# A change to a kernel

A Trainium2 kernel in raw Bass. Each change is traced through the code before it is run; then its result is given, and at the end why.

## The inputs

From the reference program:

~~~python
kernel_name = 'mk_xattn_ffn_d1_seqx_r8_694b48'
~~~

The reference program's inputs, by name, type and shape:

~~~text
x: float32 [8, 256, 128]
ctx_2048: float32 [8, 512, 256]
L0_xattn_w_qkv: float32 [384, 128]
L0_xattn_w_proj: float32 [128, 128]
L0_xattn_b_proj: float32 [128]
L0_ffn_conf_w: float32 [8, 128]
L0_ffn_conf_b: float32 [8]
L0_ffn_gate_w: float32 [8, 512, 128]
L0_ffn_up_w: float32 [8, 512, 128]
L0_ffn_down_w: float32 [8, 128, 512]
L0_ffn_wealth: float32 [8]
~~~

## The kernel

This version passes the check below.

~~~python
from contextlib import ExitStack
import numpy as np
import concourse.bass as bass
from concourse import mybir
F32 = mybir.dt.float32
F32R = mybir.dt.float32r
I32 = mybir.dt.int32
ALU = mybir.AluOpType
ACT = mybir.ActivationFunctionType
AX = mybir.AxisListType
P = 128
B, N, C = 8, 256, 128
NC_ = 512
HEADS, D = 16, 8
QT = N // P
CT = NC_ // P
KT = CT + QT
KEYS = KT * P
TILES = B * QT
G = 4
T = HEADS // G
QUADS = B * T
ROWS = 32
SPLIT = 3 * D
SCALE = float(D) ** -0.5
EPS = 1e-5
E, I = 8, 512
IC = I // P
BANK = 512
def layernorm(vec, act, src, dst, stats, aggr, rstd, done):
    stats_in, aggr_in, std_in, rstd_in, norm_out = done
    def vector_stats():
        for i in range(TILES):
            vec.bn_stats(stats[:, i, :], src[:, i, :])\
               .then_inc(stats_in, 1)
        for i in range(TILES):
            vec.wait_ge(stats_in, i + 1)
            vec.bn_aggr(aggr[:, i, :], stats[:, i, :]).then_inc(aggr_in, 1)
    def scalar_std(eps):
        act.wait_ge(aggr_in, TILES)
        act.activation(rstd[:, 0, :], aggr[:, :, 1], ACT.Sqrt, bias=eps, scale=1.0).then_inc(std_in, 1)
    def vector_norm(i, first=False):
        if first:
            vec.wait_ge(std_in, 1)
            vec.reciprocal(rstd[:, 1, :], rstd[:, 0, :]).then_inc(rstd_in, 1)
            vec.wait_ge(rstd_in, 1)
        vec.tensor_scalar(dst[:, i, :], src[:, i, :], aggr[:, i, 0:1], rstd[:, 1, i:i + 1],
                          ALU.subtract, ALU.mult).then_inc(norm_out, 1)
    return vector_stats, scalar_std, vector_norm
def project(nc, m, d):
    with ExitStack() as ctx:
        sem = lambda name: ctx.enter_context(nc.semaphore(name))
        x_in, w_in = sem("x_in"), sem("w_in")
        ident_zero, ident_done, const_done = sem("ident_zero"), sem("ident_done"), sem("const_done")
        ln = [sem(n) for n in ("ln1_stats", "ln1_aggr", "ln1_std", "ln1_rstd", "ln1_norm")]
        xt_filled, xt_copied = sem("xt_filled"), sem("xt_copied")
        qkv_filled, qkv_copied = sem("qkv_filled"), sem("qkv_copied")
        bias_filled, bias_copied = sem("bias_filled"), sem("bias_copied")
        stats = ctx.enter_context(nc.sbuf_tensor("ln1_stats_sb", [P, TILES, 6], F32))
        aggr = ctx.enter_context(nc.sbuf_tensor("ln1_aggr_sb", [P, TILES, 2], F32))
        rstd = ctx.enter_context(nc.sbuf_tensor("ln1_rstd_sb", [P, 2, TILES], F32))
        xn = ctx.enter_context(nc.sbuf_tensor("xn", [P, TILES, C], F32))
        xnT = ctx.enter_context(nc.sbuf_tensor("xnT", [P, 2, P], F32))
        wqkv = ctx.enter_context(nc.sbuf_tensor("wqkv", [P, 3 * C], F32))
        xt_ps = [ctx.enter_context(nc.psum_tensor(f"xt_ps{i}", [P, BANK], F32)) for i in range(2)]
        qkv_ps = [ctx.enter_context(nc.psum_tensor(f"qkv_ps{i}", [P, BANK], F32)) for i in range(2)]
        block = ctx.enter_context(nc.Block())
        @block.sync
        def _(sp):
            sp.dma_start(m.x[:], d["x"].rearrange("b (t p) c -> p (b t) c", p=P)).then_inc(x_in, 16)
            sp.dma_start(wqkv[:], d["w_qkvT"]).then_inc(w_in, 16)
            sp.dma_start(m.wproj[:], d["w_projT"]).then_inc(w_in, 16)
            sp.dma_start(m.bproj[:], d["b_proj"].rearrange("(a c) -> a c", a=1)).then_inc(w_in, 16)
            for b in range(B):
                sp.dma_start(m.context[:, b * CT:(b + 1) * CT, :],
                             d["ctx"][b].rearrange("(t p) f -> p t f", p=P)).then_inc(m.context_in[b], 16)
            for w, src in ((m.gate, "gateT"), (m.up, "upT")):
                sp.dma_start(w[:], d[src].rearrange("e p i -> p e i")).then_inc(m.gate_up_in, 16)
        @block.gpsimd
        def _(pool):
            pool.memset(m.ident[:], 0.0).then_inc(ident_zero, 1)
            pool.memset(m.ones[:], 1.0).then_inc(const_done, 1)
            pool.memset(m.eps[:], EPS).then_inc(const_done, 1)
            pool.wait_ge(ident_zero, 1)
            pool.affine_select(out=m.ident[:], in_=m.ident[:], compare_op=ALU.not_equal, fill=1.0, base=0,
                               pattern=[[-1, P]], channel_multiplier=1).then_inc(ident_done, 1)
            pool.wait_ge(ident_done, 1)
            pool.tensor_copy(m.ident_r[:], m.ident[:]).then_inc(ident_done, 1)
            pool.memset(m.key_rows[:, :, :, :, SPLIT:SPLIT + 2].bitcast(F32), 1.0).then_inc(const_done, 1)
            pool.memset(m.key_rows[:, :, :, :, SPLIT + 2:ROWS].bitcast(F32), 0.0).then_inc(const_done, 1)
            pool.memset(m.query_rows[:, :, :, :, SPLIT:ROWS].bitcast(F32), 0.0).then_inc(const_done, 1)
            pool.memset(m.value_cols[:, :, :, :, D:D + 1], 1.0).then_inc(const_done, 1)
            pool.memset(m.value_cols[:, :, :, :, D + 1:ROWS], 0.0).then_inc(const_done, 1)
        @block.vector
        def _(vec):
            vector_stats, _, vector_norm = layernorm(vec, None, m.x, xn, stats, aggr, rstd, ln)
            vec.wait_ge(x_in, 16)
            vector_stats()
            vector_norm(0, first=True)
            vector_norm(1)
            vec.wait_ge(bias_filled, 1)
            vec.tensor_copy(m.bias[:], xt_ps[0][:, 0:C]).then_inc(bias_copied, 1)
            for i in range(TILES):
                if i + 2 < TILES:
                    vector_norm(i + 2)
                vec.wait_ge(xt_filled, i + 1)
                if i >= 2:
                    vec.wait_ge(qkv_filled, i - 1)
                vec.tensor_copy(xnT[:, i % 2, :], xt_ps[i % 2][:, 0:P]).then_inc(xt_copied, 1)
            vec.wait_ge(bias_copied, 1)
            vec.tensor_tensor(m.x[:], m.x[:], m.bias[:].unsqueeze(1).to_broadcast([P, TILES, C]), ALU.add)
        @block.scalar
        def _(act):
            _, scalar_std, _ = layernorm(None, act, m.x, xn, stats, aggr, rstd, ln)
            act.wait_ge(const_done, 2)
            scalar_std(m.eps[:])
            for i in range(TILES):
                act.wait_ge(qkv_filled, i + 1)
                act.activation(m.qkv[:, i, 0:C], qkv_ps[i % 2][:, 0:C], ACT.Copy, scale=SCALE)
                act.activation(m.qkv[:, i, C:3 * C], qkv_ps[i % 2][:, C:3 * C], ACT.Copy).then_inc(qkv_copied, 1)
        @block.tensor
        def _(pe):
            pe.wait_ge(w_in, 48)
            pe.wait_ge(const_done, 1)
            pe.matmul(xt_ps[0][:, 0:C], m.ones[0:1, :], m.bproj[0:1, :], start=True, stop=True).then_inc(bias_filled, 1)
            pe.wait_ge(ident_done, 1)
            for i in range(TILES + 1):
                if i < TILES:
                    pe.wait_ge(ln[4], i + 1)
                    if i == 0:
                        pe.wait_ge(bias_copied, 1)
                    if i >= 2:
                        pe.wait_ge(xt_copied, i - 1)
                    pe.transpose(xt_ps[i % 2][:, 0:P], xn[:, i, :], m.ident[:]).then_inc(xt_filled, 1)
                if i >= 1:
                    j = i - 1
                    pe.wait_ge(xt_copied, j + 1)
                    if j >= 2:
                        pe.wait_ge(qkv_copied, j - 1)
                    pe.matmul(qkv_ps[j % 2][:, 0:3 * C], xnT[:, j % 2, :], wqkv[:], start=True, stop=True)\
                      .then_inc(qkv_filled, 1)
UNIT_BANKS = 2
UNITS = KT
MAXES = 3 * G
EARLY = 3 * MAXES // 4
SHIFT_SLOT, OUT_SLOT, ATTN_SLOT, KEYS_SLOT, QUERIES_SLOT = 2, 3, 4, 4, 5
PV_SLOTS = [(), (0,), (1,), (2,), (3, 4), (5,)]
def attend(nc, m, d):
    with ExitStack() as ctx:
        sem = lambda name: ctx.enter_context(nc.semaphore(name))
        high_ready = sem("high_ready")
        rows_ready = sem("rows_ready")
        values_ready = sem("values_ready")
        keys_filled, keys_copied = sem("keys_filled"), sem("keys_copied")
        plain_copied = sem("plain_copied")
        max_filled, max_done = sem("max_filled"), sem("max_done")
        negmax_ready = sem("negmax_ready")
        shifted_filled, shifted_copied = sem("shifted_filled"), sem("shifted_copied")
        exp_filled, exp_done = sem("exp_filled"), sem("exp_done")
        pv_filled, pv_copied = sem("pv_filled"), sem("pv_copied")
        out_filled, out_done = sem("out_filled"), sem("out_done")
        attnT_filled, attnT_copied = sem("attnT_filled"), sem("attnT_copied")
        proj_filled, proj_done = sem("proj_filled"), sem("proj_done")
        blocks_zero = sem("blocks_zero")
        chain = sem("chain")
        rsum_ready = sem("rsum_ready")
        max_part = ctx.enter_context(nc.sbuf_tensor("max_part", [P, 2, G, 2, QT], F32))
        rowmax = ctx.enter_context(nc.sbuf_tensor("rowmax", [P, 2, G, QT], F32))
        plain = [ctx.enter_context(nc.sbuf_tensor(f"plain{i}", [P, G, N], F32R)) for i in range(2)]
        shifted = [ctx.enter_context(nc.sbuf_tensor(f"shifted{i}", [P, G, N], F32R)) for i in range(2)]
        probs = [ctx.enter_context(nc.sbuf_tensor(f"probs{i}", [P, KT, G, N], F32)) for i in range(2)]
        pv_sb = ctx.enter_context(nc.sbuf_tensor("pv_sb", [P, N], F32))
        rsum = ctx.enter_context(nc.sbuf_tensor("rsum", [P, 2, QT, G, 1], F32))
        attn = ctx.enter_context(nc.sbuf_tensor("attn", [P, QT, C], F32))
        attnT = ctx.enter_context(nc.sbuf_tensor("attnT", [P, QT, P], F32))
        exp_ps = [ctx.enter_context(nc.psum_tensor(f"exp_ps{i}", [P, UNIT_BANKS * BANK], F32)) for i in range(2)]
        max_ps = [ctx.enter_context(nc.psum_tensor(f"max_ps{i}", [P, BANK], F32)) for i in range(2)]
        pv_ps = ctx.enter_context(nc.psum_tensor("pv_ps", [P, BANK], F32))
        shared_ps = ctx.enter_context(nc.psum_tensor("shared_ps", [P, BANK], F32))
        shared_r = shared_ps[:].bitcast(F32R)
        block = ctx.enter_context(nc.Block())
        def steps(engine, step):
            for s in range(3):
                step(Step(0, s))
            with engine.Fori(0, B - 2) as b:
                for r in range(3, T + 3):
                    step(Step(b, r))
            for b in range(B - 2, B):
                for r in range(3, T + 3):
                    step(Step(b, r))
        class Step:
            def __init__(self, b, r):
                self.b, self.r, self.s = b, r, b * T + r
                inner = not isinstance(b, int)
                self.transposes = inner or self.s + 3 < QUADS
                self.early_maxes = inner or self.s + 2 < QUADS
                self.maxes = inner or self.s + 1 < QUADS
                self.scores = inner or self.s < QUADS
                self.product = inner or 1 <= self.s <= QUADS
                self.output = inner or 2 <= self.s < QUADS + 2
                self.transpose_out = r == T + 1
                self.project = r == T + 2
        @block.gpsimd
        def _(pool):
            heads = lambda ap: ap.rearrange("p k (g d) -> p k g d", d=D)
            def fill_rows(b, t, values):
                cols = lambda first: slice(first + G * D * t, first + G * D * (t + 1))
                ctx_k = heads(m.context[:, bass.ts(b, CT), cols(0)])
                own_k = heads(m.qkv[:, bass.ts(b, QT), cols(C)])
                own_q = heads(m.qkv[:, bass.ts(b, QT), cols(0)])
                kr, qr = m.key_rows[:, t], m.query_rows[:, t]
                for src, dst in ((ctx_k, kr[:, 0:CT]), (own_k, kr[:, CT:KT])):
                    pool.tensor_copy(dst[:, :, :, 0:D], src).then_inc(high_ready, 1)
                    pool.tensor_copy(dst[:, :, :, 2 * D:3 * D], src).then_inc(high_ready, 1)
                pool.tensor_copy(qr[:, :, :, 0:D], own_q).then_inc(high_ready, 1)
                pool.tensor_copy(qr[:, :, :, D:2 * D], own_q).then_inc(high_ready, 1)
                values()
                pool.tensor_tensor(kr[:, 0:CT, :, D:2 * D], ctx_k, kr[:, 0:CT, :, 0:D], ALU.subtract)\
                    .then_inc(rows_ready, 1)
                pool.tensor_tensor(kr[:, CT:KT, :, D:2 * D], own_k, kr[:, CT:KT, :, 0:D], ALU.subtract)\
                    .then_inc(rows_ready, 1)
                pool.tensor_tensor(qr[:, :, :, 2 * D:3 * D], own_q, qr[:, :, :, 0:D], ALU.subtract)\
                    .then_inc(rows_ready, 1)
            def fill_values(b, t):
                cols = lambda first: slice(first + G * D * t, first + G * D * (t + 1))
                pool.tensor_copy(m.value_cols[:, t, 0:CT, :, 0:D], heads(m.context[:, bass.ts(b, CT), cols(C)]))\
                    .then_inc(values_ready, 1)
                pool.tensor_copy(m.value_cols[:, t, CT:KT, :, 0:D], heads(m.qkv[:, bass.ts(b, QT), cols(2 * C)]))\
                    .then_inc(values_ready, 1)
            for half in plain + shifted:
                pool.memset(half[:].bitcast(F32), 0.0).then_inc(blocks_zero, 1)
            for b in range(B):
                pool.wait_ge(m.context_in[b], 16)
            def fill_quad(b, t):
                s = b * T + t
                def values():
                    if not (isinstance(b, int) and t == 0):
                        if not isinstance(b, int):
                            pool.wait_ge(pv_filled, s - T)
                        pool.wait_ge(high_ready, s * 6 + 6)
                        fill_values(b if t else b - 1, (t - 1) % T)
                    else:
                        pool.wait_ge(high_ready, 6)
                fill_rows(b, t, values)
            for t in range(T):
                fill_quad(0, t)
            with pool.Fori(1, B) as b:
                for t in range(T):
                    pool.wait_ge(shifted_filled, b * T + (t - T + 1))
                    fill_quad(b, t)
            pool.wait_ge(pv_filled, QUADS - T)
            fill_values(B - 1, T - 1)
        @block.scalar
        def _(act):
            def copy_keys(s, t, half):
                act.wait_ge(keys_filled, s * 2 + (half + 1))
                cols = slice(half * BANK, min((half + 1) * BANK, KEYS))
                act.activation(m.keys[:, t, cols], shared_r[:, 0:cols.stop - cols.start], ACT.Copy)\
                   .then_inc(keys_copied, 1)
                for g in range(G if half else 0):
                    rows = slice(ROWS * g, ROWS * g + SPLIT)
                    act.activation(plain[t % 2][rows, g, :], shared_r[rows, N:2 * N], ACT.Copy)\
                       .then_inc(plain_copied, 1)
            def copy_shifted(s, parity):
                act.wait_ge(shifted_filled, s + 1)
                for g in range(G):
                    rows = slice(ROWS * g, ROWS * (g + 1))
                    act.activation(shifted[parity][rows, g, :], shared_r[rows, 0:N], ACT.Copy)\
                       .then_inc(shifted_copied, 1)
            def step(g):
                b, r, s = g.b, g.r, g.s
                for u in range(UNITS):
                    if u == SHIFT_SLOT and g.maxes:
                        copy_shifted(s + 1, (r + 1) % 2)
                    if u == ATTN_SLOT and g.transpose_out:
                        act.wait_ge(attnT_filled, b + 1)
                        act.activation(attnT[:], shared_ps[:, 0:QT * P].rearrange("p (q n) -> p q n", n=P), ACT.Copy)\
                           .then_inc(attnT_copied, 1)
                    if u == KEYS_SLOT and g.transposes:
                        copy_keys(s + 3, (r + 3) % T, 0)
                    if u == QUERIES_SLOT and g.transposes:
                        copy_keys(s + 3, (r + 3) % T, 1)
                    if g.scores:
                        if u == 0 and (g.output or r >= 2):
                            act.wait_ge(pv_filled, s - 1)
                        act.wait_ge(exp_filled, s * UNITS + (u + 1))
                        act.activation(probs[r % 2][:, u], exp_ps[u % 2][:].rearrange("p (g n) -> p g n", n=N),
                                       ACT.Exp).then_inc(exp_done, 1)
                    if u == 0 and g.output:
                        act.wait_ge(pv_filled, s - 1)
                        if r > 2:
                            act.wait_ge(out_filled, s - 2)
                        act.activation(pv_sb[:], pv_ps[:, 0:N], ACT.Copy).then_inc(pv_copied, 1)
            act.wait_ge(blocks_zero, 4)
            for q in range(2):
                copy_keys(q, q, 0)
                copy_keys(q, q, 1)
            copy_shifted(0, 0)
            copy_keys(2, 2, 0)
            copy_keys(2, 2, 1)
            steps(act, step)
        @block.vector
        def _(vec):
            def reduce_unit(s, w, par):
                g, part = divmod(w, 3)
                vec.wait_ge(max_filled, s * MAXES + (w + 1))
                if part < 2:
                    out, bank = max_part[:, par, g, 0, part:part + 1], max_ps[w % 2][:]
                else:
                    out, bank = max_part[:, par, g, 1, :], max_ps[w % 2][:].rearrange("p (q n) -> p q n", n=N)
                vec.reduce_max(out, bank, axis=AX.X).then_inc(max_done, 1)
            def negate_max(s, t, par):
                slot = lambda n: m.query_rows[:, t, :, :, n].rearrange("p q g -> p g q")
                vec.wait_ge(max_done, s * MAXES + MAXES)
                vec.tensor_tensor(rowmax[:, par], max_part[:, par, :, 0], max_part[:, par, :, 1], ALU.max)\
                   .then_inc(chain, 1)
                vec.wait_ge(chain, s * 2 + 1)
                vec.tensor_scalar(slot(SPLIT), rowmax[:, par], -1.0, None, ALU.mult).then_inc(chain, 1)
                vec.wait_ge(chain, s * 2 + 2)
                vec.scalar_tensor_tensor(slot(SPLIT + 1), rowmax[:, par], -1.0, slot(SPLIT), ALU.mult, ALU.subtract)\
                   .then_inc(negmax_ready, 1)
            def normalize(g):
                t, par = (g.r - 2) % T, g.r % 2
                quad_out = shared_ps[:, 0:QT * P].rearrange("p (q g k) -> p q g k", q=QT, g=G)
                vec.wait_ge(out_filled, g.s - 1)
                vec.reciprocal(rsum[:, par], quad_out[:, :, :, D:D + 1]).then_inc(rsum_ready, 1)
                vec.wait_ge(rsum_ready, g.s - 1)
                if g.project:
                    vec.wait_ge(attnT_filled, g.b + 1)
                vec.tensor_tensor(attn[:, :, G * D * t:G * D * (t + 1)].rearrange("p q (g k) -> p q g k", g=G),
                                  quad_out[:, :, :, 0:D], rsum[:, par].to_broadcast([P, QT, G, D]), ALU.mult)\
                   .then_inc(out_done, 1)
            def step(g):
                b, r, s = g.b, g.r, g.s
                if g.maxes:
                    reduce_unit(s + 1, EARLY, (r + 1) % 2)
                if g.project:
                    vec.wait_ge(proj_filled, b + 1)
                    vec.tensor_tensor(m.x[:, bass.ts(b, QT), :],
                                      shared_ps[:, 0:QT * C].rearrange("p (q c) -> p q c", c=C),
                                      m.x[:, bass.ts(b, QT), :], ALU.add).then_inc(proj_done, 1)
                if g.maxes:
                    for w in range(EARLY + 1, MAXES):
                        reduce_unit(s + 1, w, (r + 1) % 2)
                    negate_max(s + 1, (r + 1) % T, (r + 1) % 2)
                for w in range(EARLY):
                    if g.early_maxes:
                        reduce_unit(s + 2, w, r % 2)
                    if w == EARLY // 3 and g.output:
                        normalize(g)
            for w in range(MAXES):
                reduce_unit(0, w, 0)
            negate_max(0, 0, 0)
            for w in range(EARLY):
                reduce_unit(1, w, 1)
            steps(vec, step)
        @block.tensor
        def _(pe):
            def transpose_rows(s, t, half):
                if half == 0:
                    pe.wait_ge(rows_ready, s * 3 + 3)
                else:
                    pe.wait_ge(keys_copied, s * 2 + 1)
                for k in range(4 * half, 4 * half + 4):
                    tile = m.key_rows[:, t, k] if k < KT else m.query_rows[:, t, k - KT]
                    mm = pe.transpose(shared_r[:, (k % 4) * P:(k % 4 + 1) * P],
                                      tile.rearrange("p g k -> p (g k)"), m.ident_r[:])
                mm.then_inc(keys_filled, 1)
            def max_unit(s, w, t, wait=True):
                g, part = divmod(w, 3)
                if w == 0:
                    pe.wait_ge(keys_copied, s * 2 + 2)
                    pe.wait_ge(plain_copied, s * G + G)
                if wait:
                    pe.wait_ge(max_done, s * MAXES + (w - 1))
                if part < 2:
                    mm = pe.matmul(max_ps[w % 2][:], plain[t % 2][:, g, part * P:(part + 1) * P],
                                   m.keys[:, t, 0:NC_], start=True, stop=True)
                else:
                    for q in range(QT):
                        mm = pe.matmul(max_ps[w % 2][:, q * N:(q + 1) * N],
                                       plain[t % 2][:, g, q * P:(q + 1) * P], m.keys[:, t, NC_:KEYS],
                                       start=True, stop=True)
                mm.then_inc(max_filled, 1)
            def shift_rows(s, t):
                pe.wait_ge(negmax_ready, s + 1)
                for q in range(QT):
                    mm = pe.transpose(shared_r[:, q * P:(q + 1) * P],
                                      m.query_rows[:, t, q].rearrange("p g k -> p (g k)"), m.ident_r[:])
                mm.then_inc(shifted_filled, 1)
            def exp_unit(s, u, t, par, wait=True):
                if u == 0:
                    pe.wait_ge(shifted_copied, s * G + G)
                if wait:
                    pe.wait_ge(exp_done, s * UNITS + (u - 1))
                for half in range(UNIT_BANKS):
                    mm = pe.matmul(exp_ps[u % 2][:, half * BANK:(half + 1) * BANK], m.keys[:, t, u * P:(u + 1) * P],
                                   shifted[par][:, 2 * half:2 * half + 2, :], start=True, stop=True)
                mm.then_inc(exp_filled, 1)
            def pv_tile(s, k, t, par):
                if k == 0:
                    pe.wait_ge(exp_done, s * UNITS + UNITS)
                    pe.wait_ge(values_ready, s * 2 + 2)
                    pe.wait_ge(pv_copied, s)
                for g in range(G):
                    mm = pe.matmul(pv_ps[ROWS * g:ROWS * (g + 1), 0:N], m.value_cols[:, t, k, g, :],
                                   probs[par][:, k, g, :], start=(k == 0), stop=(k == KT - 1))
                if k == KT - 1:
                    mm.then_inc(pv_filled, 1)
            def step(g):
                b, r, s = g.b, g.r, g.s
                t, par = r % T, r % 2
                t1, t2 = (r + 1) % T, (r + 2) % T
                units = [(s + 1, w, t1) for w in range(EARLY, MAXES)] if g.maxes else []
                units += [(s + 2, w, t2) for w in range(EARLY)] if g.early_maxes else []
                def next_max():
                    if units:
                        max_unit(*units.pop(0))
                for u in range(UNITS):
                    next_max()
                    if u == 0 and g.project:
                        pe.wait_ge(attnT_copied, b + 1)
                        if g.early_maxes:
                            pe.wait_ge(plain_copied, s * G + 3 * G)
                        for q in range(QT):
                            mm = pe.matmul(shared_ps[:, q * C:(q + 1) * C], attnT[:, q, :], m.wproj[:],
                                           start=True, stop=True)
                        mm.then_inc(proj_filled, 1)
                    if u == SHIFT_SLOT and g.maxes:
                        if g.early_maxes:
                            pe.wait_ge(keys_copied, s * 2 + 6)
                            pe.wait_ge(plain_copied, s * G + 3 * G)
                        else:
                            pe.wait_ge(out_done, s - 2)
                        if g.project:
                            pe.wait_ge(proj_done, b + 1)
                        shift_rows(s + 1, t1)
                    if u == OUT_SLOT and g.output:
                        if g.maxes:
                            pe.wait_ge(shifted_copied, s * G + 2 * G)
                        else:
                            pe.wait_ge(out_done, s - 2)
                        pe.wait_ge(pv_copied, s - 1)
                        for q in range(QT):
                            mm = pe.transpose(shared_ps[:, q * P:(q + 1) * P], pv_sb[:, q * P:(q + 1) * P], m.ident[:])
                        mm.then_inc(out_filled, 1)
                    if u == ATTN_SLOT and g.transpose_out:
                        pe.wait_ge(out_done, s - 1)
                        for q in range(QT):
                            mm = pe.transpose(shared_ps[:, q * P:(q + 1) * P], attn[:, q, :], m.ident[:])
                        mm.then_inc(attnT_filled, 1)
                    if g.scores:
                        exp_unit(s, u, t, par, wait=r > 0 or u >= 2)
                    if u == KEYS_SLOT and g.transposes:
                        if g.output:
                            pe.wait_ge(out_done, s - 1)
                        else:
                            pe.wait_ge(shifted_copied, s * G + 2 * G)
                        if g.transpose_out:
                            pe.wait_ge(attnT_copied, b + 1)
                        transpose_rows(s + 3, (r + 3) % T, 0)
                    if u == QUERIES_SLOT and g.transposes:
                        transpose_rows(s + 3, (r + 3) % T, 1)
                    next_max()
                    if g.product:
                        for k in PV_SLOTS[u]:
                            pv_tile(s - 1, k, (r - 1) % T, 1 - par)
            transpose_rows(0, 0, 0)
            transpose_rows(0, 0, 1)
            for q in range(1, 2):
                pe.wait_ge(keys_copied, 2)
                pe.wait_ge(plain_copied, G)
                transpose_rows(q, q, 0)
                transpose_rows(q, q, 1)
            for w in range(MAXES):
                max_unit(0, w, 0, wait=w >= 2)
            pe.wait_ge(keys_copied, 4)
            pe.wait_ge(plain_copied, 2 * G)
            shift_rows(0, 0)
            pe.wait_ge(shifted_copied, G)
            transpose_rows(2, 2, 0)
            transpose_rows(2, 2, 1)
            for w in range(EARLY):
                max_unit(1, w, 1)
            steps(pe, step)
class Memory:
    def __init__(self, nc, ctx):
        sb = lambda name, shape, dt=F32: ctx.enter_context(nc.sbuf_tensor(name, shape, dt))
        self.x = sb("x", [P, TILES, C])
        self.context = sb("context", [P, B * CT, 2 * C])
        self.qkv = sb("qkv", [P, TILES, 3 * C])
        self.key_rows = sb("key_rows", [P, T, KT, G, ROWS], F32R)
        self.query_rows = sb("query_rows", [P, T, QT, G, ROWS], F32R)
        self.value_cols = sb("value_cols", [P, T, KT, G, ROWS])
        self.keys = sb("keys", [P, T, KEYS], F32R)
        self.wproj = sb("wproj", [P, C])
        self.bproj = sb("bproj", [1, C])
        self.bias = sb("bias", [P, C])
        self.ones = sb("ones", [P, P])
        self.eps = sb("eps_sb", [P, 1])
        self.ident = sb("ident", [P, P])
        self.ident_r = sb("ident_r", [P, P], F32R)
        self.gate, self.up = sb("gate", [P, E, I]), sb("up", [P, E, I])
        self.gate_up_in = ctx.enter_context(nc.semaphore("gate_up_in"))
        self.context_in = [ctx.enter_context(nc.semaphore(f"context_in{b}")) for b in range(B)]
def build(nc, d, out):
    with ExitStack() as ctx:
        m = Memory(nc, ctx)
        project(nc, m, d)
        attend(nc, m, d)
        experts(nc, m, d, out)
CHUNK = 4
CHUNKS = TILES // CHUNK
def experts(nc, m, d, out):
    with ExitStack() as ctx:
        sem = lambda name: ctx.enter_context(nc.semaphore(name))
        sb = lambda name, shape, dt=F32: ctx.enter_context(nc.sbuf_tensor(name, shape, dt))
        psum = lambda name: ctx.enter_context(nc.psum_tensor(name, [P, BANK], F32))
        ln = [sem(n) for n in ("ln2_stats", "ln2_aggr", "ln2_std", "ln2_rstd", "ln2_norm")]
        router_in, down_in, mask_zero, mask_ready = sem("router_in"), sem("down_in"), sem("mask_zero"), sem("mask_ready")
        ht_filled, ht_copied = sem("ht_filled"), sem("ht_copied")
        const_filled, const_copied = sem("const_filled"), sem("const_copied")
        logits_filled, logits_done, conf_done = sem("logits_filled"), sem("logits_done"), sem("conf_done")
        gap_ready, weights_done = sem("gap_ready"), sem("weights_done")
        route = sem("route")
        gate_filled, up_filled = sem("gate_filled"), sem("up_filled")
        silu_done, act_done = sem("silu_done"), sem("act_done")
        y_filled, y_done = sem("y_filled"), sem("y_done")
        stored = sem("stored")
        stats, aggr, rstd = sb("ln2_stats_sb", [P, TILES, 6]), sb("ln2_aggr_sb", [P, TILES, 2]), sb("ln2_rstd_sb", [P, 2, TILES])
        h = sb("h", [P, TILES, C])
        hT = sb("hT", [P, TILES * P])
        down = sb("down", [P, E, IC, C])
        conf_w = sb("conf_w", [P, E])
        conf_rows = sb("conf_rows", [1, 2 * E])
        conf_all = sb("conf_all", [P, 2, E])
        earlier = sb("earlier", [P, E, E])
        z, bids = sb("z", [P, TILES, E]), sb("bids", [P, TILES, E])
        pair, pair2 = sb("pair", [P, TILES, E, E]), sb("pair2", [P, TILES, E, E])
        rank = sb("rank", [P, TILES, E])
        top = sb("top", [P, 2, TILES, E])
        picked = sb("picked", [P, 2, TILES, E])
        best = sb("best", [P, 2, TILES, 1])
        gap, weight = sb("gap", [P, 2, TILES, 1]), sb("weight", [P, 2, TILES, 1])
        combine = sb("combine", [P, TILES, E])
        silu = sb("silu", [P, 2, BANK])
        act_T = sb("act_T", [P, 2, IC, BANK])
        t_ps = [psum(f"t_ps{i}") for i in range(2)]
        gate_ps, up_ps = [psum(f"gate_ps{i}") for i in range(2)], [psum(f"up_ps{i}") for i in range(2)]
        y_ps = [psum(f"y_ps{i}") for i in range(2)]
        block = ctx.enter_context(nc.Block())
        @block.sync
        def _(sp):
            sp.dma_start(conf_w[:], d["conf_wT"]).then_inc(router_in, 16)
            sp.dma_start(conf_rows[:, 0:E], d["conf_b"].rearrange("(a e) -> a e", a=1)).then_inc(router_in, 16)
            sp.dma_start(conf_rows[:, E:2 * E], d["wealth"].rearrange("(a e) -> a e", a=1)).then_inc(router_in, 16)
            sp.dma_start(down[:], d["downT"].rearrange("e (c p) h -> p e c h", p=P)).then_inc(down_in, 16)
            sp.wait_ge(y_done, CHUNKS * E * CHUNK)
            sp.dma_start(out.rearrange("b (t p) c -> p (b t) c", p=P), m.x[:]).then_inc(stored, 16)
            sp.wait_ge(stored, 16)
        @block.gpsimd
        def _(pool):
            pool.memset(earlier[:], 1.0).then_inc(mask_zero, 1)
            pool.wait_ge(mask_zero, 1)
            pool.affine_select(out=earlier[:], in_=earlier[:], compare_op=ALU.is_gt, fill=0.0, base=0,
                               pattern=[[1, E], [-1, E]], channel_multiplier=0).then_inc(mask_ready, 1)
        @block.scalar
        def _(act):
            _, scalar_std, _ = layernorm(None, act, m.x, h, stats, aggr, rstd, ln)
            scalar_std(m.eps[:])
            for k in range(CHUNKS):
                act.wait_ge(ht_filled, k + 1)
                act.activation(hT[:, k * BANK:(k + 1) * BANK], t_ps[k % 2][:], ACT.Copy).then_inc(ht_copied, 1)
            act.wait_ge(logits_done, 1)
            act.activation(bids[:], z[:], ACT.Sigmoid).then_inc(conf_done, 1)
            act.wait_ge(gap_ready, 2)
            act.activation(weight[:], gap[:], ACT.Sigmoid).then_inc(weights_done, 1)
            with act.Fori(0, CHUNKS) as c:
                for e in range(E):
                    for i in range(IC):
                        n = (c * E + e) * IC + i
                        act.wait_ge(gate_filled, n + 1)
                        if e * IC + i >= 2:
                            act.wait_ge(act_done, n - 1)
                        else:
                            act.wait_ge(act_done, c * (E * IC))
                        act.activation(silu[:, i % 2, :], gate_ps[i % 2][:], ACT.Silu).then_inc(silu_done, 1)
        @block.vector
        def _(vec):
            vector_stats, _, vector_norm = layernorm(vec, None, m.x, h, stats, aggr, rstd, ln)
            vector_stats()
            for i in range(TILES):
                vector_norm(i, first=i == 0)
            vec.wait_ge(const_filled, 1)
            vec.tensor_copy(conf_all[:], t_ps[0][:, 0:2 * E].rearrange("p (k e) -> p k e", e=E)).then_inc(const_copied, 1)
            vec.wait_ge(const_copied, 1)
            vec.wait_ge(logits_filled, 1)
            over_tiles = lambda ap: ap.unsqueeze(1).to_broadcast([P, TILES, E])
            vec.tensor_tensor(z[:], t_ps[1][:, 0:TILES * E].rearrange("p (t e) -> p t e", e=E),
                              over_tiles(conf_all[:, 0, :]), ALU.add).then_inc(logits_done, 1)
            steps = [0]
            def then(op):
                steps[0] += 1
                op.then_inc(route, 1)
                vec.wait_ge(route, steps[0])
            vec.wait_ge(conf_done, 1)
            then(vec.tensor_tensor(bids[:], bids[:], over_tiles(conf_all[:, 1, :]), ALU.mult))
            pairs = [P, TILES, E, E]
            this, other = bids[:].unsqueeze(3).to_broadcast(pairs), bids[:].unsqueeze(2).to_broadcast(pairs)
            vec.wait_ge(mask_ready, 1)
            then(vec.tensor_tensor(pair[:], other, this, ALU.is_equal))
            then(vec.tensor_tensor(pair[:], pair[:], earlier[:].unsqueeze(1).to_broadcast(pairs), ALU.mult))
            then(vec.tensor_tensor(pair2[:], other, this, ALU.is_gt))
            then(vec.tensor_tensor(pair[:], pair[:], pair2[:], ALU.add))
            then(vec.tensor_reduce(rank[:], pair[:], axis=AX.X, op=ALU.add))
            for k in range(2):
                then(vec.tensor_scalar(top[:, k], rank[:], float(k), None, ALU.is_equal))
                then(vec.tensor_tensor(picked[:, k], top[:, k], bids[:], ALU.mult))
                then(vec.tensor_reduce(best[:, k, :, 0], picked[:, k], axis=AX.X, op=ALU.add))
            for k in range(2):
                vec.tensor_tensor(gap[:, k], best[:, k], best[:, 1 - k], ALU.subtract).then_inc(gap_ready, 1)
            vec.wait_ge(weights_done, 1)
            for k in range(2):
                then(vec.tensor_tensor(picked[:, k], top[:, k], weight[:, k].to_broadcast([P, TILES, E]), ALU.mult))
            then(vec.tensor_tensor(combine[:], picked[:, 0], picked[:, 1], ALU.add))
            def product(n, i, act_buf, y_before):
                vec.wait_ge(silu_done, n + 1)
                vec.wait_ge(up_filled, n + 1)
                if i == 0:
                    vec.wait_ge(y_filled, y_before)
                vec.tensor_tensor(act_T[:, act_buf, i, :], up_ps[i % 2][:], silu[:, i % 2, :], ALU.mult)\
                   .then_inc(act_done, 1)
            def add_y(tile0, n, e):
                vec.wait_ge(y_filled, n + 1)
                for k in range(CHUNK):
                    vec.scalar_tensor_tensor(m.x[:, bass.ds(tile0 + k, 1), :].rearrange("p a c -> p (a c)"),
                                             y_ps[e % 2][:, k * C:(k + 1) * C],
                                             combine[:, bass.ds(tile0 + k, 1), e:e + 1].rearrange("p a c -> p (a c)"),
                                             m.x[:, bass.ds(tile0 + k, 1), :].rearrange("p a c -> p (a c)"),
                                             ALU.mult, ALU.add).then_inc(y_done, 1)
            with vec.Fori(0, CHUNKS) as c:
                for e in range(E):
                    n = c * E + e
                    for i in range(IC):
                        product(n * IC + i, i, e % 2, n - 1 if e else c * E)
                    if e:
                        vec.wait_ge(y_done, (n - 1) * CHUNK)
                        add_y(c * CHUNK, n - 1, e - 1)
                vec.wait_ge(y_done, (c * E + (E - 1)) * CHUNK)
                add_y(c * CHUNK, c * E + (E - 1), E - 1)
        @block.tensor
        def _(pe):
            for k in range(CHUNKS):
                pe.wait_ge(ln[4], (k + 1) * CHUNK)
                if k >= 2:
                    pe.wait_ge(ht_copied, k - 1)
                for i in range(CHUNK):
                    mm = pe.transpose(t_ps[k % 2][:, i * P:(i + 1) * P], h[:, k * CHUNK + i, :], m.ident[:])
                mm.then_inc(ht_filled, 1)
            pe.wait_ge(ht_copied, CHUNKS)
            pe.wait_ge(router_in, 48)
            pe.matmul(t_ps[0][:, 0:2 * E], m.ones[0:1, :], conf_rows[0:1, :], start=True, stop=True)\
              .then_inc(const_filled, 1)
            for i in range(TILES):
                mm = pe.matmul(t_ps[1][:, i * E:(i + 1) * E], hT[:, i * P:(i + 1) * P], conf_w[:], start=True, stop=True)
            mm.then_inc(logits_filled, 1)
            pe.wait_ge(m.gate_up_in, 32)
            pe.wait_ge(down_in, 16)
            def hidden(c, e):
                n0 = (c * E + e) * IC
                for i in range(IC):
                    for w, ps, filled, used in ((m.gate, gate_ps, gate_filled, silu_done), (m.up, up_ps, up_filled, act_done)):
                        if e * IC + i >= 2:
                            pe.wait_ge(used, n0 + (i - 1))
                        else:
                            pe.wait_ge(used, c * (E * IC))
                        pe.matmul(ps[i % 2][:], w[:, e, i * P:(i + 1) * P], hT[:, bass.ts(c, BANK)], start=True, stop=True)\
                          .then_inc(filled, 1)
            def output(c, e):
                n = c * E + e
                pe.wait_ge(act_done, n * IC + IC)
                if e >= 2:
                    pe.wait_ge(y_done, (n - 1) * CHUNK)
                else:
                    pe.wait_ge(y_done, c * (E * CHUNK))
                for k in range(CHUNK):
                    for i in range(IC):
                        mm = pe.matmul(y_ps[e % 2][:, k * C:(k + 1) * C], act_T[:, e % 2, i, k * P:(k + 1) * P],
                                       down[:, e, i, :], start=(i == 0), stop=(i == IC - 1))
                mm.then_inc(y_filled, 1)
            with pe.Fori(0, CHUNKS) as c:
                for e in range(E):
                    hidden(c, e)
                    if e:
                        output(c, e - 1)
                output(c, E - 1)
def kernel(x, ctx_2048, L0_xattn_w_qkv, L0_xattn_w_proj, L0_xattn_b_proj, L0_ffn_conf_w, L0_ffn_conf_b,
           L0_ffn_gate_w, L0_ffn_up_w, L0_ffn_down_w, L0_ffn_wealth):
    import concourse.bacc as bacc
    from concourse.bass_utils import run_bass_kernel_spmd
    t = lambda a: np.ascontiguousarray(np.swapaxes(np.asarray(a), -1, -2))
    arrays = {
        "x": np.asarray(x), "ctx": np.asarray(ctx_2048), "w_qkvT": t(L0_xattn_w_qkv),
        "w_projT": t(L0_xattn_w_proj), "b_proj": np.asarray(L0_xattn_b_proj),
        "conf_wT": t(L0_ffn_conf_w), "conf_b": np.asarray(L0_ffn_conf_b), "wealth": np.asarray(L0_ffn_wealth),
        "gateT": t(L0_ffn_gate_w), "upT": t(L0_ffn_up_w), "downT": t(L0_ffn_down_w),
    }
    nc = bacc.Bacc("TRN2", target_bir_lowering=False, num_devices=1)
    d = {k: nc.dram_tensor(f"{k}_dram", a.shape, mybir.dt.from_np(a.dtype), kind="ExternalInput").ap() for k, a in arrays.items()}
    out = nc.dram_tensor("out_dram", (B, N, C), F32, kind="ExternalOutput").ap()
    build(nc, d, out)
    r = run_bass_kernel_spmd(nc, [{f"{k}_dram": a for k, a in arrays.items()}], core_ids=[0])
    return r.results[0]["out_dram"]
~~~

## The check

Each version is built for the chip and then run in the instruction-level simulator with its race detector on. The run must end, and the outputs must be finite and agree with the reference within bounds. A version can fail by a data race, a semaphore race, a deadlock, NaN or inf, wrong values, a read of memory that it has not written, or a refusal by the build. The simulator fills memory that was never written with NaN and refuses most reads of bytes that still belong to an earlier tile.

## Change 1, to the kernel above

~~~diff
--- before.py
+++ after.py
@@ -27,6 +27,9 @@
 E, I = 8, 512
 IC = I // P
 BANK = 512
+def wait_for(engine, sem, value):
+    if not isinstance(value, int) or value > 0:
+        engine.wait_ge(sem, value)
 def layernorm(vec, act, src, dst, stats, aggr, rstd, done):
     stats_in, aggr_in, std_in, rstd_in, norm_out = done
     def vector_stats():
@@ -234,9 +237,8 @@
             def fill_quad(b, t):
                 s = b * T + t
                 def values():
-                    if not (isinstance(b, int) and t == 0):
-                        if not isinstance(b, int):
-                            pool.wait_ge(pv_filled, s - T)
+                    if not (isinstance(b, int) and b == 0 and t == 0):
+                        wait_for(pool, pv_filled, s - T)
                         pool.wait_ge(high_ready, s * 6 + 6)
                         fill_values(b if t else b - 1, (t - 1) % T)
                     else:
@@ -244,7 +246,10 @@
                 fill_rows(b, t, values)
             for t in range(T):
                 fill_quad(0, t)
-            with pool.Fori(1, B) as b:
+            for t in range(T):
+                pool.wait_ge(shifted_filled, t + 1)
+                fill_quad(1, t)
+            with pool.Fori(2, B) as b:
                 for t in range(T):
                     pool.wait_ge(shifted_filled, b * T + (t - T + 1))
                     fill_quad(b, t)
@@ -575,16 +580,16 @@
             act.activation(bids[:], z[:], ACT.Sigmoid).then_inc(conf_done, 1)
             act.wait_ge(gap_ready, 2)
             act.activation(weight[:], gap[:], ACT.Sigmoid).then_inc(weights_done, 1)
-            with act.Fori(0, CHUNKS) as c:
+            def chunk(c):
                 for e in range(E):
                     for i in range(IC):
                         n = (c * E + e) * IC + i
                         act.wait_ge(gate_filled, n + 1)
-                        if e * IC + i >= 2:
-                            act.wait_ge(act_done, n - 1)
-                        else:
-                            act.wait_ge(act_done, c * (E * IC))
+                        wait_for(act, act_done, n - 1 if e * IC + i >= 2 else c * (E * IC))
                         act.activation(silu[:, i % 2, :], gate_ps[i % 2][:], ACT.Silu).then_inc(silu_done, 1)
+            chunk(0)
+            with act.Fori(1, CHUNKS) as c:
+                chunk(c)
         @block.vector
         def _(vec):
             vector_stats, _, vector_norm = layernorm(vec, None, m.x, h, stats, aggr, rstd, ln)
@@ -627,7 +632,7 @@
                 vec.wait_ge(silu_done, n + 1)
                 vec.wait_ge(up_filled, n + 1)
                 if i == 0:
-                    vec.wait_ge(y_filled, y_before)
+                    wait_for(vec, y_filled, y_before)
                 vec.tensor_tensor(act_T[:, act_buf, i, :], up_ps[i % 2][:], silu[:, i % 2, :], ALU.mult)\
                    .then_inc(act_done, 1)
             def add_y(tile0, n, e):
@@ -638,16 +643,19 @@
                                              combine[:, bass.ds(tile0 + k, 1), e:e + 1].rearrange("p a c -> p (a c)"),
                                              m.x[:, bass.ds(tile0 + k, 1), :].rearrange("p a c -> p (a c)"),
                                              ALU.mult, ALU.add).then_inc(y_done, 1)
-            with vec.Fori(0, CHUNKS) as c:
+            def chunk(c):
                 for e in range(E):
                     n = c * E + e
                     for i in range(IC):
                         product(n * IC + i, i, e % 2, n - 1 if e else c * E)
                     if e:
-                        vec.wait_ge(y_done, (n - 1) * CHUNK)
+                        wait_for(vec, y_done, (n - 1) * CHUNK)
                         add_y(c * CHUNK, n - 1, e - 1)
                 vec.wait_ge(y_done, (c * E + (E - 1)) * CHUNK)
                 add_y(c * CHUNK, c * E + (E - 1), E - 1)
+            chunk(0)
+            with vec.Fori(1, CHUNKS) as c:
+                chunk(c)
         @block.tensor
         def _(pe):
             for k in range(CHUNKS):
@@ -670,30 +678,27 @@
                 n0 = (c * E + e) * IC
                 for i in range(IC):
                     for w, ps, filled, used in ((m.gate, gate_ps, gate_filled, silu_done), (m.up, up_ps, up_filled, act_done)):
-                        if e * IC + i >= 2:
-                            pe.wait_ge(used, n0 + (i - 1))
-                        else:
-                            pe.wait_ge(used, c * (E * IC))
+                        wait_for(pe, used, n0 + (i - 1) if e * IC + i >= 2 else c * (E * IC))
                         pe.matmul(ps[i % 2][:], w[:, e, i * P:(i + 1) * P], hT[:, bass.ts(c, BANK)], start=True, stop=True)\
                           .then_inc(filled, 1)
             def output(c, e):
                 n = c * E + e
                 pe.wait_ge(act_done, n * IC + IC)
-                if e >= 2:
-                    pe.wait_ge(y_done, (n - 1) * CHUNK)
-                else:
-                    pe.wait_ge(y_done, c * (E * CHUNK))
+                wait_for(pe, y_done, (n - 1) * CHUNK if e >= 2 else c * (E * CHUNK))
                 for k in range(CHUNK):
                     for i in range(IC):
                         mm = pe.matmul(y_ps[e % 2][:, k * C:(k + 1) * C], act_T[:, e % 2, i, k * P:(k + 1) * P],
                                        down[:, e, i, :], start=(i == 0), stop=(i == IC - 1))
                 mm.then_inc(y_filled, 1)
-            with pe.Fori(0, CHUNKS) as c:
+            def chunk(c):
                 for e in range(E):
                     hidden(c, e)
                     if e:
                         output(c, e - 1)
                 output(c, E - 1)
+            chunk(0)
+            with pe.Fori(1, CHUNKS) as c:
+                chunk(c)
 def kernel(x, ctx_2048, L0_xattn_w_qkv, L0_xattn_w_proj, L0_xattn_b_proj, L0_ffn_conf_w, L0_ffn_conf_b,
            L0_ffn_gate_w, L0_ffn_up_w, L0_ffn_down_w, L0_ffn_wealth):
     import concourse.bacc as bacc
~~~

### Trace

1. Inventory.
 - New helper `wait_for(engine, sem, value)`: emits `wait_ge` when `value` is not an int or is above 0.
 - `fill_quad` on Pool: the guard in `values` becomes `not (isinstance(b, int) and b == 0 and t == 0)`, and the `pv_filled` wait goes through `wait_for`. It touches `value_cols`, `pv_filled`, `high_ready`.
 - Pool loop: batch 1 is written out with waits on `shifted_filled`; the Fori starts at 2.
 - ScalarE experts: body becomes `chunk(c)`, peeled for c=0; touches `silu`, `gate_filled`, `act_done`.
 - VectorE `product`: `y_filled` wait through `wait_for`. VectorE body: `chunk(c)`, peeled; `y_done` wait through `wait_for`; touches `act_T`, `m.x`, `y_ps`.
 - TensorE `hidden`/`output`: waits through `wait_for`, loop peeled; touches `gate_ps`, `up_ps`, `y_ps`, `act_T`.
 No buffer, bank, shape or semaphore is added.

2. Pool, batch 0. `s = t`. For t=0 the guard is false, so the else branch waits `high_ready >= 6` with no `fill_values`, as before. For t=1: `s - T = -3`, no wait emitted; then `high_ready >= 12` and `fill_values(0, 0)`. t=3 has -1, no wait, `high_ready >= 24`, `fill_values(0, 2)`. The old code skipped `pv_filled` here too, because b was an int. Same stream.

3. Pool, batch 1, now with an int b. Would the old guard's int test have dropped the t=0 fill? The new guard has `b == 0`, so for b=1, t=0 it is true: `s = 4`, `s - T = 0`, no wait, then `high_ready >= 30`, then `fill_values(0, 3)`. The old loop's first trip waited on `pv_filled >= 0`, which every state meets. Slot 3 of `value_cols` has had no earlier batch in it, so no product of it is pending. Its ones and zeros come from the previous block. Closed.
 t=1: `s - T = 1`, waits `pv_filled >= 1`, then `fill_values(1, 0)` overwrites slot 0, whose reader was product 0. That product's last matmul raises `pv_filled` to 1. t=2 waits 2 for slot 1; t=3 waits 3 for slot 2. All three waits survive since the values are positive.

4. The `shifted_filled` waits of batch 1: `t + 1` gives 1, 2, 3, 4. The old formula `b * T + (t - T + 1)` with b=1 gives 4 + t - 3 = t + 1. These guard `query_rows[:, t]` and `key_rows[:, t]` against rewriting. `shift_rows(s, t)` reads the query rows for quad s and raises the count to s+1; the key transposes for the same quad come before it in TensorE order, and MATMULs complete in program order by the Trainium skill's TensorE page. Same protection.

5. Pool from b=2. `s - T` is a loop expression, so `isinstance(value, int)` is false and the wait is emitted: b=2, t=0 waits `pv_filled >= 4`, then fills (1, 3), whose slot was last read by product 3, which sets the count to 4. b=7, t=3: `s = 31`, waits 27 and fills (7, 2); slot 2's previous user was quad 26, count 27. `high_ready` at b=2, t=0 is 54 = 9 quads × 6; quads 0 to 8 have posted six each, which includes the six just issued. The tail waits `QUADS - T = 28` and fills (7, 3). `values_ready` totals 2 per fill × 32 = 64, and `pv_tile` for quad 31 waits 64. `rows_ready` is 3 × 32 = 96 against `31*3+3 = 96`. Each batch is filled exactly once: 0, 1, 2..7.

6. Could unrolling batch 1 stall? Pool at b=1, t=0 needs `shifted_filled >= 1`, from TensorE's prologue `shift_rows(0, 0)`. That prologue needs quads 0 and 1 only before it, filled already. `pv_tile` for quad 3 needs `values_ready >= 8`: (0,0), (0,1), (0,2), then (0,3) from b=1, t=0, reachable after count 1. Same dependencies as the old loop.

7. ScalarE, c=0. e=0, i=0: `gate_filled >= 1`, value `c * (E * IC) = 0`, no wait. i=1: 0, no wait. i=2: `n - 1 = 1`, waits `act_done >= 1` before overwriting `silu[:, 0]`; the reader is product 0. Last: n=31, waits `gate_filled >= 32`, `act_done >= 30`. c=1, i=0: expression 32, emitted; i=2: n=34, waits 33. c=3, last: n=127, waits 126. Is a buffer written unguarded in the first two trips? `silu[:, 0]` and `silu[:, 1]` are fresh, so there is no earlier reader. Python parses the argument as `(n - 1) if ... else (c * ...)`, as intended.

8. VectorE, c=0. `product` at e=0: `y_before = 0`, skipped; `act_T` buffer 0 is fresh. e=1: `n - 1 = 0`, skipped; buffer 1 is fresh. e=2: `y_before = 1`, waits `y_filled >= 1` before reusing buffer 0; output 0 reads it and posts 1. c=1, e=0 waits 8: every output of chunk 0 including buffer 0's e=6. c=1, e=1: `n - 1 = 8`, covers e=7 of chunk 0 in buffer 1.
 `y_done` at e=1: `(n - 1) * CHUNK = 0`, skipped. Does `add_y(0, 0, 0)` then read `m.x` before a same-engine write lands? The last writers are attend's final additions in the preceding block; `vector_stats()` in this block reads `m.x` at once with no semaphore, and the sem chain from `stats_in` to `route` orders everything after. The removed wait on 0 ordered nothing. `combine` was completed by `then(...)`, which waits on `route`. At e=2 the wait is 4, so the read-modify-write of tiles 0 to 3 follows the four previous additions. The trailing wait in chunk 0 is `7 * 4 = 28`; c=1, e=1 waits `8 * 4 = 32`. Nothing lost.

9. TensorE, c=0. e=0, i=0 and 1: value 0, skipped, the banks of `gate_ps` and `up_ps` being unused in this block. i=2: `0 + 1 = 1` on `silu_done` and on `act_done`. c=1, i=0: 32 on both, emitted. `output(0, 0)`: `act_done >= 4`, `y_done` value 0 skipped; `output(0, 1)`: 0 skipped; bank 1 fresh. `output(0, 2)`: `(2 - 1) * 4 = 4`, which means y 0 has been evacuated from bank 0. `output(1, 0)`: 32, after all of chunk 0. `start=(i == 0)` groups are sequential per column region, unchanged: each group finishes before the next opens.

10. Do static offsets build where loop variables used to stand? `bass.ts(c, BANK)` with c=0 is the documented slice form, and `bass.ts(b, QT)` already takes int b in attend. `bass.ds(tile0 + k, 1)` with ints 0 to 3 is new. It denotes one tile; its definition is not printed. If it yields a one-long slice, the middle dimension stays and `"p a c -> p (a c)"` gives [128, 128]; `combine[...]` gives [128, 1]. Dtypes are float32 throughout, so alignment holds. This is the only small unknown.

11. Can the peeling let a wait be met by a different increment? Every semaphore still counts monotonically from 0, and each peeled trip plus Fori(1, 4) gives the old totals: `act_done` 128, `y_done` 4 × 8 × 4 = 128, which matches SP's `CHUNKS * E * CHUNK`. The engines have separate streams; all four share one count base, none resets.

12. Weighing. Every removed wait had a target of 0 or was absent before; every positive wait survives with the same number; each iteration runs once. The riskiest new access is Pool's static `fill_values(0, 3)` and then `fill_values(1, 0)` in batch 1, the second closed by `wait_for(pool, pv_filled, s - T)` at value 1. The remaining doubt is `bass.ds` with an int. The forecast is a pass.

Verdict before the run: it passes the check (chance of passing: 95 in 100).

### Result

The version passed the check.

## Why change 1 passed

A near version failed with a data race:

~~~text
RaceCondition: Single-core race (core 0)
READ(key_rows) without proper synchronization with prior op WRITE(key_rows) which is Pool instruction #63, but this READ is only synchronized with Pool instructions through #57.
Prior Instruction I-432 :  PL TensorCopy wait:S[shifted_filled]>=1 out=[dt.float32r@key_rows_set:[[3072, 128], [32, 16], [1, 8]]] in=[dt.float32@context_set+1024:[[8192, 128], [256, 4], [1, 32]]]  update:S[high_ready]++1
[cut]
~~~

From that version to this one:

~~~diff
--- before.py
+++ after.py
@@ -238,5 +238,5 @@
                 s = b * T + t
                 def values():
-                    if not (isinstance(b, int) and t == 0):
+                    if not (isinstance(b, int) and b == 0 and t == 0):
                         wait_for(pool, pv_filled, s - T)
                         pool.wait_ge(high_ready, s * 6 + 6)
~~~

The easiest place to break is Pool batch 1, now unrolled with an int `b`. In `fill_rows`, the three subtractions read `key_rows` and `query_rows` columns that three of the six copies have just written, and only the wait inside `values()` orders them. For b=1, t=0, `s` is 4. The guard `not (isinstance(b, int) and b == 0 and t == 0)` is true, so `pool.wait_ge(high_ready, s * 6 + 6)` waits for 30, which is all five quads' copies. `fill_values(0, 3)` follows.

The near version kept `isinstance(b, int) and t == 0`. Batch 1, t=0 therefore took the else branch, `pool.wait_ge(high_ready, 6)`, long since met. The message's write carries `shifted_filled>=1`, reads `context_set+1024` (batch 1) and writes the 16 rows of 8 columns of slot 0: the first copy of that quad. The reader is not named; it is likely the first subtraction. The Trainium skill's GPSIMD page says consecutive Pool instructions are no barrier between cores; the race itself is the message's rule.

That branch also skipped `fill_values(0, 3)`, leaving `values_ready` at 62 while the last product waits for 64 (not run).

In the kernel before the change, the loop variable was no int, so the same guard line was true there. The dropped waits of the experts block all had target 0.

On a chip. No chip run of this version is shown, and a pass in the simulator leaves that open.

The trace in hindsight. Step 3 decided it: it asked whether the int test would drop the t=0 fill, found the new guard true for b=1, and got `high_ready >= 30`. It did not say what that wait orders: the subtractions' reads of the fresh copies in `key_rows` and `query_rows`. Step 12 then named the value fills as the riskiest access. The result settles step 10's doubt: `bass.ds` with an int builds and gives right values in the simulator.

To carry over. When an iteration is peeled from a device loop into Python, evaluate every `isinstance(b, int)` guard for the peeled index, and check that the semaphore target on the chosen branch still covers the writes just issued.
